# Pooling the diagonal-block buffers over `s1` and `o1`, and loading xT directly into the blocks of `zr`

A Trainium2 kernel in raw Bass, reviewed for correctness before it was run.

## The reference

~~~python
import numpy as np
import jax
import jax.numpy as jnp
def _softmax(x, axis=-1):
    return jax.nn.softmax(x, axis=axis)
def _gelu(x):
    return jax.nn.gelu(x, approximate=True)
def _silu(x):
    return jax.nn.silu(x)
def _sigmoid(x):
    return jax.nn.sigmoid(x)
def _layernorm(x, axis=-1, eps=1e-05):
    m = jnp.mean(x, axis=axis, keepdims=True)
    v = jnp.var(x, axis=axis, keepdims=True)
    return (x - m) / jnp.sqrt(v + eps)
def _scatter_add(tgt, idx, src, axis=0):
    return tgt.at[idx].add(src)
def _segment_sum(src, seg, n):
    return jax.ops.segment_sum(src, seg, n)
kernel_name = 'mk_adj_resnorm_d2_adj_r2_38c70a'
def setup_inputs(seed: int=0):
    np.random.seed(seed)
    _w = jnp.asarray
    def _rec_inputs():
        import jax
        import jax.numpy as jnp
        _gk = jax.random.key(seed)
        x = -0.0005207 + 1.001 * jax.random.normal(jax.random.fold_in(_gk, 1), (8192, 128), jnp.float32)
        _a = jax.random.bernoulli(jax.random.fold_in(_gk, 2), 0.00195312, (8192, 8192))
        _a = jnp.logical_or(_a, jnp.eye(8192, dtype=bool))
        _af = _a.astype(jnp.float32)
        _af = _af * jax.random.uniform(jax.random.fold_in(_gk, 3), (8192, 8192), jnp.float32, 0.05, 1)
        adj = _af
        return (x, adj)
    x, adj = _rec_inputs()
    def _L0_gnn_setup():
        import jax, jax.numpy as jnp
        import numpy as np
        N = 8192
        C = 128
        F = 128
        key = jax.random.key(seed)
        k1, k2, k3, k4 = jax.random.split(key, 4)
        X = jax.random.normal(k1, (N, C), dtype=jnp.float32)
        adj = jax.random.uniform(k2, (N, N), dtype=jnp.float32)
        W = jax.random.normal(k3, (C, F), dtype=jnp.float32) * 0.05
        b = jax.random.normal(k4, (F,), dtype=jnp.float32) * 0.05
        return {'X': X, 'adj': adj, 'W': W, 'b': b}
    _L0_gnn_all = _L0_gnn_setup()
    _L0_gnn_in = {k: v for k, v in _L0_gnn_all.items() if k in ('W', 'b')}
    del _L0_gnn_all
    def _L1_gnn_setup():
        import jax, jax.numpy as jnp
        import numpy as np
        EPS = 1e-06
        PN_SCALE = 1.0
        def pair_norm(x):
            x = x - jnp.mean(x, axis=0, keepdims=True)
            rownorm_mean = jnp.sqrt(jnp.mean(jnp.sum(x * x, axis=1) + EPS))
            return PN_SCALE * x / rownorm_mean
        key = jax.random.key(seed)
        k1, k2, k3, k4 = jax.random.split(key, 4)
        N, IN, OUT = (8192, 128, 128)
        x = jax.random.normal(k1, (N, IN), dtype=jnp.float32)
        adj = jax.random.uniform(k2, (N, N), dtype=jnp.float32)
        bound = float(np.sqrt(6.0 / (IN + OUT)))
        weight = jax.random.uniform(k3, (IN, OUT), dtype=jnp.float32, minval=-bound, maxval=bound)
        self_weight = jax.random.uniform(k4, (IN, OUT), dtype=jnp.float32, minval=-bound, maxval=bound)
        return {'x': x, 'adj': adj, 'weight': weight, 'self_weight': self_weight}
    _L1_gnn_all = _L1_gnn_setup()
    _L1_gnn_in = {k: v for k, v in _L1_gnn_all.items() if k in ('weight', 'self_weight')}
    del _L1_gnn_all
    return {'x': x, 'adj': adj, 'L0_gnn_W': _L0_gnn_in['W'], 'L0_gnn_b': _L0_gnn_in['b'], 'L1_gnn_weight': _L1_gnn_in['weight'], 'L1_gnn_self_weight': _L1_gnn_in['self_weight']}
def reference(x, adj, L0_gnn_W, L0_gnn_b, L1_gnn_weight, L1_gnn_self_weight):
    import jax
    import jax.numpy as jnp
    def _L0_gnn_ref(X, adj, W, b):
        import jax, jax.numpy as jnp
        import numpy as np
        N = 8192
        C = 128
        F = 128
        adj_hat = adj + jnp.eye(adj.shape[0], dtype=adj.dtype)
        d_inv_sqrt = 1.0 / jnp.sqrt(jnp.sum(adj_hat, axis=1))
        adj_norm = adj_hat * d_inv_sqrt[:, None] * d_inv_sqrt[None, :]
        out = adj_norm @ (X @ W) + b
        return jax.nn.relu(out)
    def _L1_gnn_ref(x, adj, weight, self_weight):
        import jax, jax.numpy as jnp
        import numpy as np
        EPS = 1e-06
        PN_SCALE = 1.0
        def pair_norm(x):
            x = x - jnp.mean(x, axis=0, keepdims=True)
            rownorm_mean = jnp.sqrt(jnp.mean(jnp.sum(x * x, axis=1) + EPS))
            return PN_SCALE * x / rownorm_mean
        support = x @ weight
        output = support + adj @ support
        output = output + x @ self_weight
        output = jax.nn.relu(output)
        return pair_norm(output)
    x = _layernorm(x + _L0_gnn_ref(x, adj, L0_gnn_W, L0_gnn_b), axis=-1)
    x = _layernorm(x + _L1_gnn_ref(x, adj, L1_gnn_weight, L1_gnn_self_weight), axis=-1)
    return x
_drawn_inputs = setup_inputs
def setup_inputs(seed=0):
    import zlib
    import numpy as np
    out = dict(_drawn_inputs(seed))
    spreads = {}
    factors = {}
    for name, (base, spread) in spreads.items():
        noise = np.random.default_rng([zlib.crc32(name.encode()), seed]).standard_normal(out[name].shape)
        drawn = base * np.exp(spread * noise) if base else spread * noise
        out[name] = jnp.asarray(drawn.astype(out[name].dtype))
    for name, factor in factors.items():
        out[name] = (out[name] * factor).astype(out[name].dtype)
    return out
~~~

## The kernel before

This version passed the check below.

Parts that the change does not touch are left out, as marked.

~~~python
import concourse.bass as bass
from concourse import mybir
from collections import defaultdict, deque
from contextlib import ExitStack
from dataclasses import dataclass, field
@dataclass
class Chunk:
    kind: str
    row: int
    col: int
    q: int
    layers: tuple = ()
    cached: bool = False
    act: bool = False
    summed: bool = False
    low: int = -1
    sum_with: tuple = ()
    summed_as: int = -1
    stage: int = -1
    tail: int = -1
    buf: str = ""
    load: int = -1
# ... lines 23 to 45 left out
def graph_kernel(nc, x, xT, adjT, adjN, W0, b_rows, W1, Wself, out):
    f32 = mybir.dt.float32
    f32r = mybir.dt.float32r
    ACT = mybir.ActivationFunctionType
    ALU = mybir.AluOpType
    AX = mybir.AxisListType
    P = 128
    N = x.shape[0]
    F = x.shape[1]
    assert F == P
    BLK = 1024
    NB = N // BLK
    assert NB == 8
    Q = 4
    JB = 2
    TILE = JB * BLK
    HALF = 512
    H = 2
    G = HALF // P
    BG = BLK // P
    DEEP = 4
    PLACES = 4
    QUARTER = P // 4
    EPS_LN = 1e-5
    EPS_PN = 1e-6
    L0, L1 = 0, 1
    EXTRA = {6: [(4, 5)], 7: [(5, 6), (2, 6)]}
    chunks = []
    visits = []
    def multiply_block(into, row, col, layers, visit, **more):
        for q in range(Q):
            into.append(Chunk("mul", row, col, q, layers=layers, visit=visit, **more))
# ... lines 78 to 80 left out
    TAIL = 2 * Q
# ... lines 82 to 115 left out
    for n in range(-Q, len(products)):
        if n >= 0:
            chunks.append(products[n])
        chunks += beside[n]
    def add_visit(row, layers, phase, cols, cached=False, **more):
        v = new_visit(row, layers, phase, **more)
        for c in cols:
            multiply_block(chunks, row, c, layers, v, cached=cached)
    add_visit(NB - 1, (L0,), 2, [NB - 1], cached=True, final=True)
    add_visit(2, (L0,), 2, [7])
    add_visit(6, (L0,), 2, [7], final=True)
# ... lines 127 to 131 left out
    for k in (1, 0):
        add_visit(k, (L0, L1), 2, list(range(NB - 1, k, -1)), final=True)
    both = {(c.row, c.col) for c in chunks if c.layers == (L0, L1)}
    for group in ((7, 6, 5, 4), (3, 2, 1, 0)):
        left = {row: new_visit(row, (L1,), 3, last=True) for row in group}
        for c in range(NB - 1, -1, -1):
            for row in group:
                if (row, c) not in both:
                    multiply_block(chunks, row, c, (L1,), left[row])
    DUAL_ROWS = [v.row for v in visits if v.layers == (L0, L1) and v.final]
    FINAL_ROWS = [v.row for v in visits if v.final]
    LAST_ROWS = [v.row for v in visits if v.last]
    assert sorted(FINAL_ROWS) == sorted(LAST_ROWS) == list(range(NB))
    ORDER = {row: m for m, row in enumerate(FINAL_ROWS)}
    done = [(c.layers[l], c.row, c.col, c.q) for c in chunks if c.kind == "mul" for l in range(len(c.layers))]
    assert len(done) == len(set(done)) == 2 * NB * NB * Q
    after_row0 = next(c for c in chunks if c.stage == 1)
    LOWS = 2 * JB
    slices = act_sums = dve_sums = summed = tiles = 0
    for chunk in chunks:
        if chunk.kind == "mul":
            chunk.base = slices
            slices += JB
            if chunk.summed:
                chunk.low = summed % LOWS
                summed += JB
                last_summed = slices
                tiles += 1
                chunk.summed_as = tiles
                chunk.freed = (("split", slices), ("tile", tiles))
            else:
                chunk.freed = (("multiplied", slices),)
            visits[chunk.visit].end = slices
        elif chunk.kind == "sum" and chunk.act:
            act_sums += 1
            chunk.freed = (("act", act_sums),)
        elif chunk.kind == "sum":
            dve_sums += 1
            chunk.freed = (("dve", dve_sums),)
    BORROWED = {"s34": NB - 1, "s56": NB - 1, "z67": 5, "z45": 3, "z23": 1}
    LATE = ("z67", "z45", "z23")
    FOR_LOWS = ("raw4", "raw5")
    free_buffers = deque([(f"raw{r}", ()) for r in range(4)] + [(b, ()) for b in BORROWED])
    own = False
    loads = defaultdict(int)
    phase1_last = {}
    late = False
    for chunk in chunks:
        if chunk.kind == "keep" or chunk.cached:
            continue
        phase = visits[chunk.visit].phase if chunk.kind == "mul" else 1
        if phase == 2 and not own:
            own = True
            free_buffers.extend((b, (("multiplied", last_summed),)) for b in FOR_LOWS)
        if phase == 3 and not late:
            late = True
            free_buffers.extend((b, (("split", chunk.base),)) for b in LATE)
        while phase < 3 and free_buffers[0][0] in BORROWED and (
                phase == 2 or chunk.stage > BORROWED[free_buffers[0][0]]):
            free_buffers.popleft()
        chunk.buf, chunk.after = free_buffers.popleft()
        loads[chunk.buf] += 1
        chunk.load = loads[chunk.buf]
        free_buffers.append((chunk.buf, chunk.freed))
        if phase == 1:
            phase1_last[chunk.buf] = chunk.freed
    places = [(None, 0)] * PLACES
    for chunk in chunks:
        for l in chunk.layers if chunk.kind == "mul" else ():
            key = (l, chunk.col, chunk.q)
            held = [i for i, (other, _) in enumerate(places) if other == key]
            i = held[0] if held else min(range(PLACES), key=lambda i: places[i][1])
            chunk.slots += (i,)
            chunk.fresh += (not held,)
            chunk.over += (places[i][1],)
            places[i] = (key, chunk.base + JB)
    kept_end = {(c.row, c.q): c.base + JB for c in chunks if c.cached}
    act_sums_of = [sum(1 for c in chunks if c.kind == "sum" and c.act and c.stage <= k) for k in range(NB)]
    free = {0: (), 1: (), 2: (("x1", NB * 2),), 3: (("s1", NB * 2), ("self", NB * 2))}
    l0_out = l1_out = dual_out = added_out = turn = 0
    rows_done = duals = 0
    for v in visits:
        v.done = rows_done
        if v.layers == (L0, L1):
            duals += 1
            v.closed = duals
            v.sets = {L0: 0, L1: 1}
            turn = 0
        else:
# ... lines 221 to 224 left out
        if L0 in v.layers:
# ... lines 226 to 230 left out
            if L1 in v.layers:
                dual_out += not v.added
                added_out += v.added
                v.out = added_out if v.added else dual_out
# ... lines 235 to 239 left out
        if v.final:
            rows_done += 1
    mul_chunks = [c for c in chunks if c.kind == "mul"]
    for a, b in zip(mul_chunks[0::2], mul_chunks[1::2]):
        assert a.summed == b.summed
# ... lines 245 to 263 left out
    def since_last(n):
        for at in range(n - 1, -1, -1):
            v = mul_chunks[at].visit
            if last_chunk[v] == at and visits[v].last:
                return visits[v], n - 1 - at
        return None, -1
    ctx = ExitStack()
    with ctx:
        def sb(name, shape, dt=f32):
            return ctx.enter_context(nc.sbuf_tensor(name, shape, dt))
        def pb(name):
            return ctx.enter_context(nc.psum_tensor(name, [P, HALF], f32))
        def sem(name):
            return ctx.enter_context(nc.semaphore(name))
        def twin(name, shape):
            with nc.sbuf_tensor(name + "_low", shape, f32r) as low:
                pass
            return sb(name, shape), low
        zr, zr_low = twin("zr", [P, NB * BLK])
        s1, s1_low = twin("s1", [P, NB * BLK])
        ux = sb("ux", [P, NB * BLK])
        o1, o1_low = twin("o1", [P, NB * BLK])
        raw_own = [twin(f"raw{r}", [P, TILE]) for r in range(6)]
        hi = [sb(f"hi{r}", [P, BLK], f32r) for r in range(DEEP)]
        rhi = [sb(f"rhi{r}", [P, JB * P], f32r) for r in range(PLACES)]
        rlo = [sb(f"rlo{r}", [P, JB * P], f32r) for r in range(PLACES)]
        t1 = sb("t1", [P, HALF])
        t2 = sb("t2", [P, HALF])
        w0 = sb("w0", [P, P])
        w1 = sb("w1", [P, P])
        wsum = sb("wsum", [P, P])
        ident = sb("ident", [P, P])
        quarters = sb("quarters", [P, NB])
        rows = sb("rows", [P, P])
        pick = sb("pick", [P, P + NB - 1], f32r)
        d = sb("d", [P, N // P])
        deg = sb("deg", [P, BG])
        sq = sb("sq", [P, BG])
        nw = sb("nw", [P, BG])
        own = sb("own", [P, BG])
        st = sb("st", [P, G, 6])
        mean = sb("mean", [P, G])
        rstd = sb("rstd", [P, BG])
        nbias = sb("nbias", [P, BG])
        mv = sb("mv", [P, 2])
        xT_blk = s1[:, 0:BLK]
        colsum = s1[:, BLK:2 * BLK]
        rsum = [s1[:, 2 * BLK + r * NB * BG:2 * BLK + (r + 1) * NB * BG] for r in range(2)]
        kept = o1
        BORROWED_AT = {"s34": (s1, s1_low, 3), "s56": (s1, s1_low, 5),
                       "z67": (zr, zr_low, 6), "z45": (zr, zr_low, 4), "z23": (zr, zr_low, 2)}
        raw = {f"raw{r}": raw_own[r][0][:, :] for r in range(6)}
        raw |= {b: t[:, k * BLK:k * BLK + TILE] for b, (t, _, k) in BORROWED_AT.items()}
        raw_low = {f"raw{r}": raw_own[r][1][:, :] for r in range(6)}
        raw_low |= {b: t[:, k * BLK:k * BLK + TILE] for b, (_, t, k) in BORROWED_AT.items()}
        ones = w1
        ost = w0[:, 0:H * NB * 6]
        pn_scale = deg[:, 1:2]
        pn_bias = deg[:, 2:3]
        roots = s1[:, 11 * (N // P):12 * (N // P)]
        MEAN, RSTD, TMP, BIAS = (f * (N // P) for f in (6, 7, 8, 9))
        BATCHES = ((0, 5), (5, 8))
        POOL_ROWS, ACT_ROWS, DVE_ROWS = (0, 1), (2, 3, 4, 7), (5, 6)
        STORES = (2, 0, 3, 4, 1, 5, 7, 6)
        acc = [[pb(f"acc{s}{h}") for h in range(H)] for s in range(2)]
        pA = pb("pA")
        pB = pb("pB")
        pC = pb("pC")
        pD = pb("pD")
        acc += [[pA, pB], [pC, pD]]
        sums = [pC, pD]
        loaded = {b: sem(f"loaded_{b}") for b in raw}
        kept_in = [sem(f"kept_in{q}") for q in range(Q)]
        consts_in = sem("consts_in")
        ident_zero = sem("ident_zero")
        ident_ready = sem("ident_ready")
        pick_zero = sem("pick_zero")
        setup = sem("setup")
        quarters_step = sem("quarters_step")
        hi_ready = sem("hi_ready")
        slice_split = sem("slice_split")
        slice_multiplied = sem("slice_multiplied")
        tile_summed = sem("tile_summed")
        act_summed = sem("act_summed")
        dve_summed = sem("dve_summed")
# ... lines 349 to 354 left out
        deg_root = sem("deg_root")
        xT_in = sem("xT_in")
        y_done = sem("y_done")
        z_ready = sem("z_ready")
        x_in = [sem(f"x_in{k}") for k in range(NB)]
# ... lines 360 to 392 left out
        dve_normed = sem("dve_normed")
        out_done = sem("out_done")
        raw_free = {"split": slice_split, "multiplied": slice_multiplied, "act": act_summed, "dve": dve_summed,
                    "tile": tile_summed}
        bank_free = {"row": row_summed, "l0": l0_read, "dual": dual_read, "added": dual_added, "l1": l1_read,
                     "x1": x1_ready, "s1": s1_ready, "self": self_added}
        block = ctx.enter_context(nc.Block())
        def half(t, k, h):
            return t[:, k * BLK + h * HALF:k * BLK + (h + 1) * HALF]
        def groups(ap):
            return ap.rearrange("p (g f) -> p g f", f=P)
        def landed(chunk):
            if chunk.kind == "keep" or chunk.cached:
                return kept_in[chunk.q], 16 * (chunk.row + 1)
            return loaded[chunk.buf], 16 * chunk.load
        def slice_of(chunk, j):
            if chunk.kind == "keep" or chunk.cached:
                return kept[:, chunk.q * TILE + j * BLK:chunk.q * TILE + (j + 1) * BLK]
            return raw[chunk.buf][:, j * BLK:(j + 1) * BLK]
        def low_of(chunk, j):
            if chunk.cached:
                return o1_low[:, chunk.q * TILE + j * BLK:chunk.q * TILE + (j + 1) * BLK]
            if chunk.summed:
                at = (chunk.low + j) % JB * BLK
                return raw_low[FOR_LOWS[(chunk.low + j) // JB]][:, at:at + BLK]
            return raw_low[chunk.buf][:, j * BLK:(j + 1) * BLK]
        @block.sync
        def _(sp):
            for chunk in chunks:
                if chunk.kind == "keep":
                    if chunk.row > 0:
                        sp.wait_ge(slice_multiplied, kept_end[chunk.row - 1, chunk.q])
                    sp.dma_start(kept[:, chunk.q * TILE:(chunk.q + 1) * TILE],
                                 adjT[chunk.row, chunk.col, chunk.q]).then_inc(kept_in[chunk.q], 16)
                elif chunk.buf:
                    for by, count in chunk.after:
                        sp.wait_ge(raw_free[by], count)
                    src = adjN if chunk.kind == "sum" else adjT
                    sp.dma_start(raw[chunk.buf], src[chunk.row, chunk.col, chunk.q]).then_inc(loaded[chunk.buf], 16)
            for k in STORES:
                if k in POOL_ROWS:
                    sp.wait_ge(pool_normed, POOL_ROWS.index(k) + 1)
                if k in ACT_ROWS:
                    sp.wait_ge(act_normed, ACT_ROWS.index(k) + 1)
                if k in DVE_ROWS:
                    sp.wait_ge(dve_normed, DVE_ROWS.index(k) + 1)
                sp.dma_start(out[k * BLK:(k + 1) * BLK, :].rearrange("(g p) f -> p g f", p=P),
                             groups(zr[:, k * BLK:(k + 1) * BLK])).then_inc(out_done, 16)
            sp.wait_ge(out_done, 16 * NB)
        @block.gpsimd
        def _(pool):
            pool.dma_start(w0[:, :], W0).then_inc(consts_in, 16)
            pool.dma_start(w1[:, :], W1).then_inc(consts_in, 16)
            pool.dma_start(t1[:, 0:P], Wself).then_inc(consts_in, 16)
            pool.dma_start(rows[:, :], b_rows).then_inc(consts_in, 16)
            pool.dma_start(xT_blk, xT[:, 0:BLK]).then_inc(xT_in, 16)
            pool.memset(ident[:, :], 0.0).then_inc(ident_zero, 1)
            pool.wait_ge(ident_zero, 1)
            pool.affine_select(out=ident[:, :], in_=ident[:, :], compare_op=ALU.not_equal, fill=1.0,
                               base=0, pattern=[[-1, P]], channel_multiplier=1).then_inc(ident_ready, 1)
            for k in range(1, NB):
                pool.wait_ge(y_done, k * H)
                pool.dma_start(xT_blk, xT[:, k * BLK:(k + 1) * BLK]).then_inc(xT_in, 16)
            pool.wait_ge(y_done, NB * H)
            pool.wait_ge(sums_closed, NB)
            for b in ("s34", "s56"):
                for by, count in phase1_last[b]:
                    pool.wait_ge(raw_free[by], count)
            for k in FINAL_ROWS:
                pool.dma_start(groups(s1[:, k * BLK:(k + 1) * BLK]),
                               x[k * BLK:(k + 1) * BLK, :].rearrange("(g p) f -> p g f", p=P)).then_inc(x_in[k], 16)
            pool.wait_ge(ln_ready, 1)
            for k in POOL_ROWS:
                for j in range(BG):
                    zg = zr[:, k * BLK + j * P:k * BLK + (j + 1) * P]
                    last = pool.tensor_scalar(zg, zg, s1[:, RSTD + k * BG + j:RSTD + k * BG + j + 1],
                                              s1[:, BIAS + k * BG + j:BIAS + k * BG + j + 1], ALU.mult, ALU.add)
                last.then_inc(pool_normed, 1)
        @block.scalar
        def _(act):
            S = nc.scalar
            def split_hi(chunk):
                for l, s, fresh, over in zip(chunk.layers, chunk.slots, chunk.fresh, chunk.over):
                    if not fresh:
                        continue
                    src = (zr, s1)[l]
                    if l == L0:
                        act.wait_ge(z_ready, chunk.col + 1)
                    else:
                        act.wait_ge(s1_ready, ORDER[chunk.col] * H + chunk.q // 2 + 1)
                    if over:
                        act.wait_ge(slice_multiplied, over)
                    at = chunk.col * BLK + chunk.q * JB * P
                    S.activation(rhi[s][:, :], src[:, at:at + JB * P], ACT.Copy)
                act.wait_ge(*landed(chunk))
                for j in range(JB):
                    n = chunk.base + j
                    if n >= DEEP:
                        act.wait_ge(slice_multiplied, n - DEEP + 1)
                    S.activation(hi[n % DEEP][:, :], slice_of(chunk, j), ACT.Copy).then_inc(hi_ready, 1)
            def sum_rows(chunk):
                act.wait_ge(*landed(chunk))
                for j in range(JB):
                    g = chunk.col * BG + chunk.q * JB + j
                    ins = S.activation(slice_of(chunk, j), slice_of(chunk, j), ACT.Copy,
                                       accum_out=rsum[chunk.row % 2][:, g:g + 1])
                ins.then_inc(act_summed, 1)
            def read_sums(k):
                act.wait_ge(sums_closed, k + 1)
                if k > 0:
                    act.wait_ge(deg_turned, k)
                for h in range(H):
                    ins = S.activation((t1, t2)[h][:, :], sums[h][:, :], ACT.Copy)
                ins.then_inc(sums_read, 1)
            def degree_root(k):
                act.wait_ge(deg_ready, k + 1)
                S.activation(sq[:, :], deg[:, :], ACT.Sqrt).then_inc(deg_root, 1)
            def copy_dual(v):
                act.wait_ge(slice_multiplied, v.end)
                for h in range(H):
                    ins = S.activation(half(o1, v.row, h), acc[v.sets[L1]][h][:, :], ACT.Copy)
                ins.then_inc(dual_read, 1)
            def root_var(k, h):
                g = ORDER[k] * H + h
                act.wait_ge(var_ready, g + 1)
                S.activation(sq[:, 0:G], nw[:, 0:G], ACT.Sqrt).then_inc(var_root, 1)
            def copy_x1T(k, h):
                g = ORDER[k] * H + h
                act.wait_ge(x1_turned, g + 1)
                if g > 0:
                    act.wait_ge(s1_made, g)
                S.activation(t2[:, :], pC[:, :], ACT.Copy).then_inc(x1T_ready, 1)
            def norm_x1(k, h):
                g = ORDER[k] * H + h
                act.wait_ge(norm_ready, g + 1)
                for j in range(G):
                    ins = S.activation(half(ux, k, h)[:, j * P:j * P + P], (pA, pB)[h][:, j * P:j * P + P], ACT.Identity,
                                       bias=nbias[:, h * G + j:h * G + j + 1], scale=rstd[:, h * G + j:h * G + j + 1])
                ins.then_inc(x1_ready, 1)
            def copy_s1(k, h):
                act.wait_ge(s1_made, ORDER[k] * H + h + 1)
                S.activation(half(s1, k, h), pC[:, :], ACT.Copy).then_inc(s1_ready, 1)
            def relu_o(v):
                act.wait_ge(l1_read, v.out)
                for h in range(H):
                    S.activation(half(o1, v.row, h), half(o1, v.row, h), ACT.Relu).then_inc(o_ready, 1)
            def after_rows(n):
                row, at = since_row(n)
                if row is None:
                    return
                if at == 3:
                    root_var(row, 0)
# ... lines 545 to 612 left out
        def _(dve):
            V = nc.vector
            class Chain:
                def __init__(self, s, base):
                    self.s, self.base, self.count = s, base, 0
                def __call__(self, ins):
                    self.count += 1
                    ins.then_inc(self.s, 1)
                    dve.wait_ge(self.s, self.base + self.count)
            V.memset(pick[:, :].bitcast(f32), 0.0).then_inc(pick_zero, 1)
            dve.wait_ge(pick_zero, 1)
# ... lines 624 to 632 left out
            def split_lo(chunk):
                for j in range(JB):
                    n = chunk.base + j
                    dve.wait_ge(hi_ready, n + 1)
                    if j == 0:
                        at = chunk.col * BLK + chunk.q * JB * P
                        for l, s, fresh in zip(chunk.layers, chunk.slots, chunk.fresh):
                            if fresh:
                                V.tensor_sub(rlo[s][:, :], (zr, s1)[l][:, at:at + JB * P], rhi[s][:, :].bitcast(f32))
                    V.tensor_sub(low_of(chunk, j), slice_of(chunk, j),
                                 hi[n % DEEP][:, :].bitcast(f32)).then_inc(slice_split, 1)
            def sum_rows(chunk):
                dve.wait_ge(*landed(chunk))
                g = chunk.col * BG + chunk.q * JB
                V.tensor_reduce(rsum[chunk.row % 2][:, g:g + JB],
                                raw[chunk.buf].rearrange("p (g j) -> p g j", g=JB),
                                AX.X, ALU.add).then_inc(dve_summed, 1)
            def sum_kept(chunk):
                k, q = chunk.row, chunk.q
                dve.wait_ge(*landed(chunk))
                if q == 0:
                    if k > 0:
                        dve.wait_ge(sums_closed, k)
                    V.tensor_add(colsum, slice_of(chunk, 0), slice_of(chunk, 1)).then_inc(col_step, 1)
                    return
                for j in range(JB):
                    dve.wait_ge(col_step, k * (JB * Q - 1) + q * JB + j - 1)
                    V.tensor_add(colsum, colsum, slice_of(chunk, j)).then_inc(col_step, 1)
            def newton(step, r, v, tmp):
                step(V.tensor_mul(tmp, r, r))
                step(V.tensor_mul(tmp, tmp, v))
                step(V.tensor_scalar(tmp, tmp, -0.5, 1.5, ALU.mult, ALU.add))
            DEG_STEPS = 6
            def degree(k):
                if k < NB - 1:
                    dve.wait_ge(act_summed, act_sums_of[k])
                    dve.wait_ge(dve_summed, sum(1 for c in chunks if c.kind == "sum" and not c.act and c.stage <= k))
                    V.tensor_reduce(own[:, :], rsum[k % 2][:, (k + 1) * BG:].rearrange("p (c g) -> p g c", g=BG),
                                    AX.X, ALU.add).then_inc(deg_step, 1)
                else:
                    V.memset(own[:, :], 0.0).then_inc(deg_step, 1)
                dve.wait_ge(deg_step, k * DEG_STEPS + 1)
                dve.wait_ge(deg_turned, k + 1)
                V.scalar_tensor_tensor(deg[:, :], own[:, :], 1.0, pA[:, 0:BG], ALU.add, ALU.add).then_inc(deg_ready, 1)
            def make_z(k):
                step = Chain(deg_step, k * DEG_STEPS + 1)
                dve.wait_ge(deg_root, k + 1)
                dk = d[:, k * BG:(k + 1) * BG]
                for b, rows in (("z23", (2, 3)), ("z45", (4, 5)), ("z67", (6, 7))):
                    if k in rows:
                        for by, count in phase1_last[b]:
                            dve.wait_ge(raw_free[by], count)
                step(V.reciprocal(dk, sq[:, :]))
                newton(step, dk, deg[:, :], nw[:, :])
                step(V.tensor_mul(dk, dk, nw[:, :]))
                for h in range(H):
                    dve.wait_ge(y_done, k * H + (h + 1))
                    last = V.tensor_mul(groups(half(zr, k, h)), groups((pA, pB)[h][:, :]),
                                        d[:, k * BG + h * G:k * BG + (h + 1) * G].unsqueeze(2).to_broadcast([P, G, P]))
                last.then_inc(z_ready, 1)
                assert step.count + 1 == DEG_STEPS
            def wait_l0(v):
                if L1 in v.layers:
                    dve.wait_ge(l0_closed, v.closed)
                else:
                    dve.wait_ge(slice_multiplied, v.end)
            def add_visit_up(v):
                wait_l0(v)
# ... lines 701 to 704 left out
            def moments(step, six, mean, var, tmp):
# ... lines 706 to 710 left out
                step(V.tensor_scalar(var, var, 1.0 / P, EPS_LN, ALU.mult, ALU.add))
                return V.tensor_add(var, var, tmp)
            SUM_STEPS, STATS_STEPS, ROOT_STEPS = 4, 3, 5
            UPD_STEPS = SUM_STEPS + STATS_STEPS + ROOT_STEPS
# ... lines 715 to 725 left out
            def update_sum(k, h):
                g = ORDER[k] * H + h
                p = (pA, pB)[h][:, :]
                step = Chain(upd_step, g * UPD_STEPS)
                dve.wait_ge(turned, g + 1)
                step(V.tensor_add(p, p, half(zr, k, h)))
                step(V.tensor_mul(groups(p), groups(p),
                                  d[:, k * BG + h * G:k * BG + (h + 1) * G].unsqueeze(2).to_broadcast([P, G, P])))
                step(V.tensor_add(groups(p), groups(p), rows[:, :].unsqueeze(1).to_broadcast([P, G, P])))
                dve.wait_ge(x_in[k], 16)
                step(V.scalar_tensor_tensor(p, p, 0.0, half(s1, k, h), ALU.max, ALU.add))
                assert step.count == SUM_STEPS, step.count
            def update_stats(k, h):
                g = ORDER[k] * H + h
                p = (pA, pB)[h][:, :]
                step = Chain(upd_step, g * UPD_STEPS + SUM_STEPS)
                for j in range(G):
                    last = V.bn_stats(st[:, j, :], p[:, j * P:j * P + P])
                step(last)
                moments(step, st[:, :, :], mean[:, :], nw[:, 0:G], deg[:, G:2 * G]).then_inc(var_ready, 1)
                assert step.count == STATS_STEPS, step.count
            def update_norm(k, h):
                g = ORDER[k] * H + h
                step = Chain(upd_step, g * UPD_STEPS + (SUM_STEPS + STATS_STEPS))
                dve.wait_ge(var_root, g + 1)
                r = rstd[:, h * G:(h + 1) * G]
                if g >= H:
                    dve.wait_ge(x1_ready, g - 1)
                step(V.reciprocal(r, sq[:, 0:G]))
                newton(step, r, nw[:, 0:G], deg[:, G:2 * G])
                step(V.tensor_mul(r, r, deg[:, G:2 * G]))
                V.scalar_tensor_tensor(nbias[:, h * G:(h + 1) * G], mean[:, :], -1.0, r,
                                       ALU.mult, ALU.mult).then_inc(norm_ready, 1)
                assert step.count == ROOT_STEPS, step.count
            def add_self(k, h):
                g = ORDER[k] * H + h
                dve.wait_ge(s1_made, g + 1)
                if k in DUAL_ROWS:
                    v = next(v for v in visits if v.row == k and v.layers == (L0, L1) and v.final)
                    dve.wait_ge(dual_added if v.added else dual_read, v.out)
                    ins = V.tensor_add(half(o1, k, h), half(o1, k, h), pD[:, :])
                else:
                    ins = V.tensor_copy(half(o1, k, h), pD[:, :])
                ins.then_inc(self_added, 1)
            def add_l1(v):
                dve.wait_ge(slice_multiplied, v.end)
                dve.wait_ge(self_added, (ORDER[v.row] + 1) * H)
                for h in range(H):
                    last = V.tensor_add(half(o1, v.row, h), half(o1, v.row, h), acc[v.sets[L1]][h][:, :])
                last.then_inc(l1_read, 1)
            def add_dual(v):
                dve.wait_ge(slice_multiplied, v.end)
                dve.wait_ge(dual_read, max(w.out for w in visits if w.layers == (L0, L1) and w.row == v.row and not w.final))
                for h in range(H):
                    last = V.tensor_add(half(o1, v.row, h), half(o1, v.row, h), acc[v.sets[L1]][h][:, :])
                last.then_inc(dual_added, 1)
            def stats_o(k):
                m = LAST_ROWS.index(k)
                for h in range(H):
                    g = m * H + h
                    dve.wait_ge(o_ready, g + 1)
                    V.bn_stats(w0[:, g * 6:(g + 1) * 6], half(o1, k, h)).then_inc(o_stats, 1)
            def after_rows(n):
                row, at = since_row(n)
                if row is None:
                    return
                if at == 0:
                    v = visits[mul_chunks[n - 1].visit]
# ... lines 794 to 854 left out
            def add_x1(k):
                for h in range(H):
                    dve.wait_ge(o_turned, k * H + (h + 1))
                    V.tensor_add(half(zr, k, h), (pA, pB)[h][:, :], half(ux, k, h)).then_inc(o_added, 1)
                for h in range(H):
                    dve.wait_ge(o_added, k * H + (h + 1))
# ... lines 861 to 891 left out
        def _(pe):
            T = nc.tensor
            closed = [0]
            def add_sums(chunk):
                pe.wait_ge(*landed(chunk))
                pe.wait_ge(sums_read, closed[0])
                to = pick[:, NB - 1 - chunk.row:NB - 1 - chunk.row + QUARTER].bitcast(f32)
                for t in range(JB * H):
# ... lines 900 to 904 left out
            def multiply(chunk):
                v = visits[chunk.visit]
                for j in range(JB):
# ... lines 908 to 910 left out
                    for l, s in zip(chunk.layers, chunk.slots):
                        banks = acc[v.sets[l]]
                        opens = chunk.opens and j == 0
                        for by, count in v.waits[l] if opens else ():
                            pe.wait_ge(bank_free[by], count)
                        a, b = rhi[s][:, j * P:(j + 1) * P], rlo[s][:, j * P:(j + 1) * P]
                        for h in range(H):
# ... lines 918 to 926 left out
                        if end and chunk.layers == (L0, L1) and l == L0:
                            last.then_inc(l0_closed, 1)
                    last.then_inc(slice_multiplied, 1)
            def close_sums(k):
                pe.wait_ge(col_step, (k + 1) * (JB * Q - 1))
                for h in range(H):
                    wide = P if k == 0 else QUARTER
                    at = 0 if k == 0 else h * QUARTER
                    last = T.matmul(sums[h][at:at + wide, :], pick[:, NB - 1 - k:NB - 1 - k + wide].bitcast(f32),
                                    colsum[:, h * HALF:(h + 1) * HALF],
                                    start=(k == 0), stop=True, skip_group_check=True)
                last.then_inc(sums_closed, 1)
                closed[0] = k + 1
            def turn_degree(k):
                pe.wait_ge(sums_read, k + 1)
                if k > 0:
                    pe.wait_ge(z_ready, k)
                for g in range(BG):
                    last = T.matmul(pA[:, g:g + 1], (t1, t2)[g // G][:, g % G * P:g % G * P + P], quarters[:, k:k + 1],
                                    start=True, stop=True)
                last.then_inc(deg_turned, 1)
            def first_product(k):
                pe.wait_ge(deg_ready, k + 1)
                pe.wait_ge(xT_in, k * 16 + 16)
                for h in range(H):
                    for g in range(G):
                        at = h * HALF + g * P
                        last = T.matmul((pA, pB)[h][:, g * P:g * P + P], xT_blk[:, at:at + P], w0[:, :],
                                        start=True, stop=True)
                    last.then_inc(y_done, 1)
            def turn(src, dst):
                for j in range(G):
                    last = T.transpose(dst[:, j * P:j * P + P], src[:, j * P:j * P + P], ident[:, :])
                return last
            def turn_sum(k, h):
                pe.wait_ge(row_summed, ORDER[k] * H + h + 1)
                turn((t1, t2)[h], (pA, pB)[h]).then_inc(turned, 1)
            def turn_x1(k, h):
                g = ORDER[k] * H + h
                pe.wait_ge(x1_ready, g + 1)
# ... lines 967 to 977 left out
            def after_rows(n):
                row, at = since_row(n)
                if row is None:
                    return
                if at == 0:
                    turn_sum(row, 0)
# ... lines 984 to 1013 left out
            for k in range(NB):
                for h in range(H):
                    pe.wait_ge(o_normed, k * H + (h + 1))
                    if k > 0:
                        pe.wait_ge(o_added, k * H + (h - 1))
                    turn((t1, t2)[h], (pA, pB)[h]).then_inc(o_turned, 1)
def kernel(x, adj, L0_gnn_W, L0_gnn_b, L1_gnn_weight, L1_gnn_self_weight):
    import numpy as np
# ... lines 1022 to 1043 left out
    args = [nc.dram_tensor(f"in_{name}", a.shape, f32, kind="ExternalInput").ap() for name, a in arrays.items()]
    out = nc.dram_tensor("out", (n, f), f32, kind="ExternalOutput").ap()
# ... lines 1046 to 1049 left out
~~~

## The change

The four fixed slots in `o1` for the kept diagonal blocks go away. A kept chunk now takes any buffer from the free list and returns it when its cached multiply is done, so `s1` and `o1` can supply seven borrowed tiles to the phase-1 loads. The single `xT_blk` staging block is removed as well: each block of xT is loaded into the block of `zr` that its own z will later overwrite. xT can then be prefetched without waiting for the preceding product, and `colsum` and `rsum` move down to the start of `s1`.

~~~diff
--- before.py
+++ after.py
@@ -147,8 +147,9 @@
     assert len(done) == len(set(done)) == 2 * NB * NB * Q
     after_row0 = next(c for c in chunks if c.stage == 1)
     LOWS = 2 * JB
     slices = act_sums = dve_sums = summed = tiles = 0
+    keeper = {(c.row, c.q): c for c in chunks if c.kind == "keep"}
     for chunk in chunks:
         if chunk.kind == "mul":
             chunk.base = slices
             slices += JB
@@ -160,25 +161,31 @@
                 chunk.summed_as = tiles
                 chunk.freed = (("split", slices), ("tile", tiles))
             else:
                 chunk.freed = (("multiplied", slices),)
+            if chunk.cached:
+                keeper[chunk.row, chunk.q].freed = chunk.freed
             visits[chunk.visit].end = slices
         elif chunk.kind == "sum" and chunk.act:
             act_sums += 1
             chunk.freed = (("act", act_sums),)
         elif chunk.kind == "sum":
             dve_sums += 1
             chunk.freed = (("dve", dve_sums),)
-    BORROWED = {"s34": NB - 1, "s56": NB - 1, "z67": 5, "z45": 3, "z23": 1}
+    IN_S1, IN_O1 = ("s23", "s45", "s67"), ("o01", "o23", "o45", "o67")
+    BORROWED = {b: NB - 1 for b in IN_S1 + IN_O1} | {"z67": 5, "z45": 3, "z23": 1}
     LATE = ("z67", "z45", "z23")
     FOR_LOWS = ("raw4", "raw5")
     free_buffers = deque([(f"raw{r}", ()) for r in range(4)] + [(b, ()) for b in BORROWED])
     own = False
     loads = defaultdict(int)
     phase1_last = {}
     late = False
     for chunk in chunks:
-        if chunk.kind == "keep" or chunk.cached:
+        if chunk.cached:
+            keep = keeper[chunk.row, chunk.q]
+            chunk.buf, chunk.load = keep.buf, keep.load
+            free_buffers.append((keep.buf, keep.freed))
             continue
         phase = visits[chunk.visit].phase if chunk.kind == "mul" else 1
         if phase == 2 and not own:
             own = True
@@ -191,9 +198,10 @@
             free_buffers.popleft()
         chunk.buf, chunk.after = free_buffers.popleft()
         loads[chunk.buf] += 1
         chunk.load = loads[chunk.buf]
-        free_buffers.append((chunk.buf, chunk.freed))
+        if chunk.kind != "keep":
+            free_buffers.append((chunk.buf, chunk.freed))
         if phase == 1:
             phase1_last[chunk.buf] = chunk.freed
     places = [(None, 0)] * PLACES
     for chunk in chunks:
@@ -204,9 +212,8 @@
             chunk.slots += (i,)
             chunk.fresh += (not held,)
             chunk.over += (places[i][1],)
             places[i] = (key, chunk.base + JB)
-    kept_end = {(c.row, c.q): c.base + JB for c in chunks if c.cached}
     act_sums_of = [sum(1 for c in chunks if c.kind == "sum" and c.act and c.stage <= k) for k in range(NB)]
     free = {0: (), 1: (), 2: (("x1", NB * 2),), 3: (("s1", NB * 2), ("self", NB * 2))}
     l0_out = l1_out = dual_out = added_out = turn = 0
     rows_done = duals = 0
@@ -305,13 +312,12 @@
         mean = sb("mean", [P, G])
         rstd = sb("rstd", [P, BG])
         nbias = sb("nbias", [P, BG])
         mv = sb("mv", [P, 2])
-        xT_blk = s1[:, 0:BLK]
-        colsum = s1[:, BLK:2 * BLK]
-        rsum = [s1[:, 2 * BLK + r * NB * BG:2 * BLK + (r + 1) * NB * BG] for r in range(2)]
-        kept = o1
-        BORROWED_AT = {"s34": (s1, s1_low, 3), "s56": (s1, s1_low, 5),
+        colsum = s1[:, 0:BLK]
+        rsum = [s1[:, BLK + r * NB * BG:BLK + (r + 1) * NB * BG] for r in range(2)]
+        BORROWED_AT = {"s23": (s1, s1_low, 2), "s45": (s1, s1_low, 4), "s67": (s1, s1_low, 6),
+                       "o01": (o1, o1_low, 0), "o23": (o1, o1_low, 2), "o45": (o1, o1_low, 4), "o67": (o1, o1_low, 6),
                        "z67": (zr, zr_low, 6), "z45": (zr, zr_low, 4), "z23": (zr, zr_low, 2)}
         raw = {f"raw{r}": raw_own[r][0][:, :] for r in range(6)}
         raw |= {b: t[:, k * BLK:k * BLK + TILE] for b, (t, _, k) in BORROWED_AT.items()}
         raw_low = {f"raw{r}": raw_own[r][1][:, :] for r in range(6)}
@@ -332,9 +338,8 @@
         pD = pb("pD")
         acc += [[pA, pB], [pC, pD]]
         sums = [pC, pD]
         loaded = {b: sem(f"loaded_{b}") for b in raw}
-        kept_in = [sem(f"kept_in{q}") for q in range(Q)]
         consts_in = sem("consts_in")
         ident_zero = sem("ident_zero")
         ident_ready = sem("ident_ready")
         pick_zero = sem("pick_zero")
@@ -401,31 +406,20 @@
             return t[:, k * BLK + h * HALF:k * BLK + (h + 1) * HALF]
         def groups(ap):
             return ap.rearrange("p (g f) -> p g f", f=P)
         def landed(chunk):
-            if chunk.kind == "keep" or chunk.cached:
-                return kept_in[chunk.q], 16 * (chunk.row + 1)
             return loaded[chunk.buf], 16 * chunk.load
         def slice_of(chunk, j):
-            if chunk.kind == "keep" or chunk.cached:
-                return kept[:, chunk.q * TILE + j * BLK:chunk.q * TILE + (j + 1) * BLK]
             return raw[chunk.buf][:, j * BLK:(j + 1) * BLK]
         def low_of(chunk, j):
-            if chunk.cached:
-                return o1_low[:, chunk.q * TILE + j * BLK:chunk.q * TILE + (j + 1) * BLK]
             if chunk.summed:
                 at = (chunk.low + j) % JB * BLK
                 return raw_low[FOR_LOWS[(chunk.low + j) // JB]][:, at:at + BLK]
             return raw_low[chunk.buf][:, j * BLK:(j + 1) * BLK]
         @block.sync
         def _(sp):
             for chunk in chunks:
-                if chunk.kind == "keep":
-                    if chunk.row > 0:
-                        sp.wait_ge(slice_multiplied, kept_end[chunk.row - 1, chunk.q])
-                    sp.dma_start(kept[:, chunk.q * TILE:(chunk.q + 1) * TILE],
-                                 adjT[chunk.row, chunk.col, chunk.q]).then_inc(kept_in[chunk.q], 16)
-                elif chunk.buf:
+                if not chunk.cached:
                     for by, count in chunk.after:
                         sp.wait_ge(raw_free[by], count)
                     src = adjN if chunk.kind == "sum" else adjT
                     sp.dma_start(raw[chunk.buf], src[chunk.row, chunk.col, chunk.q]).then_inc(loaded[chunk.buf], 16)
@@ -444,19 +438,21 @@
             pool.dma_start(w0[:, :], W0).then_inc(consts_in, 16)
             pool.dma_start(w1[:, :], W1).then_inc(consts_in, 16)
             pool.dma_start(t1[:, 0:P], Wself).then_inc(consts_in, 16)
             pool.dma_start(rows[:, :], b_rows).then_inc(consts_in, 16)
-            pool.dma_start(xT_blk, xT[:, 0:BLK]).then_inc(xT_in, 16)
+            pool.dma_start(zr[:, 0:BLK], xT[:, 0:BLK]).then_inc(xT_in, 16)
             pool.memset(ident[:, :], 0.0).then_inc(ident_zero, 1)
             pool.wait_ge(ident_zero, 1)
             pool.affine_select(out=ident[:, :], in_=ident[:, :], compare_op=ALU.not_equal, fill=1.0,
                                base=0, pattern=[[-1, P]], channel_multiplier=1).then_inc(ident_ready, 1)
             for k in range(1, NB):
-                pool.wait_ge(y_done, k * H)
-                pool.dma_start(xT_blk, xT[:, k * BLK:(k + 1) * BLK]).then_inc(xT_in, 16)
+                if k % 2 == 0:
+                    for by, count in phase1_last[f"z{k}{k + 1}"]:
+                        pool.wait_ge(raw_free[by], count)
+                pool.dma_start(zr[:, k * BLK:(k + 1) * BLK], xT[:, k * BLK:(k + 1) * BLK]).then_inc(xT_in, 16)
             pool.wait_ge(y_done, NB * H)
             pool.wait_ge(sums_closed, NB)
-            for b in ("s34", "s56"):
+            for b in IN_S1:
                 for by, count in phase1_last[b]:
                     pool.wait_ge(raw_free[by], count)
             for k in FINAL_ROWS:
                 pool.dma_start(groups(s1[:, k * BLK:(k + 1) * BLK]),
@@ -508,8 +504,12 @@
                 act.wait_ge(deg_ready, k + 1)
                 S.activation(sq[:, :], deg[:, :], ACT.Sqrt).then_inc(deg_root, 1)
             def copy_dual(v):
                 act.wait_ge(slice_multiplied, v.end)
+                if v.closed == 1:
+                    for b in IN_O1:
+                        for by, count in phase1_last[b]:
+                            act.wait_ge(raw_free[by], count)
                 for h in range(H):
                     ins = S.activation(half(o1, v.row, h), acc[v.sets[L1]][h][:, :], ACT.Copy)
                 ins.then_inc(dual_read, 1)
             def root_var(k, h):
@@ -677,12 +677,8 @@
             def make_z(k):
                 step = Chain(deg_step, k * DEG_STEPS + 1)
                 dve.wait_ge(deg_root, k + 1)
                 dk = d[:, k * BG:(k + 1) * BG]
-                for b, rows in (("z23", (2, 3)), ("z45", (4, 5)), ("z67", (6, 7))):
-                    if k in rows:
-                        for by, count in phase1_last[b]:
-                            dve.wait_ge(raw_free[by], count)
                 step(V.reciprocal(dk, sq[:, :]))
                 newton(step, dk, deg[:, :], nw[:, :])
                 step(V.tensor_mul(dk, dk, nw[:, :]))
                 for h in range(H):
@@ -759,8 +755,12 @@
                 assert step.count == ROOT_STEPS, step.count
             def add_self(k, h):
                 g = ORDER[k] * H + h
                 dve.wait_ge(s1_made, g + 1)
+                if g == 0:
+                    for b in IN_O1:
+                        for by, count in phase1_last[b]:
+                            dve.wait_ge(raw_free[by], count)
                 if k in DUAL_ROWS:
                     v = next(v for v in visits if v.row == k and v.layers == (L0, L1) and v.final)
                     dve.wait_ge(dual_added if v.added else dual_read, v.out)
                     ins = V.tensor_add(half(o1, k, h), half(o1, k, h), pD[:, :])
@@ -950,9 +950,9 @@
                 pe.wait_ge(xT_in, k * 16 + 16)
                 for h in range(H):
                     for g in range(G):
                         at = h * HALF + g * P
-                        last = T.matmul((pA, pB)[h][:, g * P:g * P + P], xT_blk[:, at:at + P], w0[:, :],
+                        last = T.matmul((pA, pB)[h][:, g * P:g * P + P], zr[:, k * BLK + at:k * BLK + at + P], w0[:, :],
                                         start=True, stop=True)
                     last.then_inc(y_done, 1)
             def turn(src, dst):
                 for j in range(G):
~~~

## The check

The check is the build for the chip, then a run in the instruction-level simulator with its race detector on. The run must end, and the outputs must be finite and agree with the reference within bounds. The ways it can end:

A. it passes
B. a data race: two accesses to the same memory (SBUF, PSUM or DRAM) that nothing orders, a PSUM bank conflict among them
C. a semaphore race: a wait that different increments can meet, or an increment or clear that is not ordered with a wait and can change what the wait sees
D. deadlock or hang: instructions wait on each other for ever, whether the build finds the cycle, the simulator stops, or the run times out
E. NaN or inf turns up in an output or on the way
F. wrong values: finite, but they differ from the reference by more than the check allows
G. a read of memory that was never written or still holds another tile's data, or an access out of bounds
H. the build refuses the kernel: no space, an operand or instruction that the hardware rules do not allow, or a check of the builder such as low-precision accumulation
I. the chip stops the program with an error

## The review, before the run

**Kept chunks.** `keeper[chunk.row, chunk.q].freed = chunk.freed` is set in the first pass, so the allocation pass sees the cached multiply's count. `phase1_last` takes the same value. DVE's `sum_kept` read precedes that multiply through `col_step`, `sums_closed`, `deg_ready` and `z_ready`. The low half is written in place through `raw_low[chunk.buf]`, and every borrowed tile has a twin. Safe.

**Free list.** There are 14 buffers at the start. Even with two generations of four keeps held, the four raw, three `s` and four `o` tiles leave three. The list is never empty. Stage 0 appears to load more than 14 chunks, so every borrowed name gets a `phase1_last` entry. In phase 2 each borrowed tile is dropped when it reaches the head.

**`s1`.** `colsum` covers 0 to 1024 and `rsum` covers 1024 to 1152. `s23` starts at 2048, so nothing overlaps. Before x overwrites `s1`, the pool waits for `y_done`, `sums_closed` and every entry of `IN_S1`. That includes row 7's keep, which is released by its own cached multiply. That multiply does not need x, so there is no cycle.

**`o1`.** The first writers are `copy_dual` (`if v.closed == 1`) and `add_self` (`if g == 0`). Both wait for all of `IN_O1`. Later writers follow in program order or through `dual_read` and `self_added`.

**`zr` data.** Blocks 2, 4 and 6 are loaded after `phase1_last` of `z23`, `z45` and `z67`. Blocks 3, 5 and 7 follow in pool order. PE reads half h before `y_done` reaches `k * H + h + 1`, and `make_z` writes that half only after that count. Dropping the waits in `make_z` is sound, provided PE's `xT_in` wait really stands for load k.

**Deadlock.** The z tiles accept only stages up to 5, 3 and 1. A keep in one of them is released by a cached multiply that should precede `first_product` of the first z block in that tile. This rests on keep chunks carrying their stage, which is set in lines not shown. A small doubt remains.

**`xT_in`, the least trusted place.** Before, `pool.wait_ge(y_done, k * H)` stood ahead of load k. PE had consumed load k-1 by then, so only one DMA was in flight on the semaphore.

That wait is gone. Load 0 is issued with `.then_inc(xT_in, 16)`. The memset and affine_select of `ident` follow, then load 1 with the same increment. `k % 2 == 0` is false for k=1, so no wait stands there. Nothing on the pool waits for load 0 to complete.

PE's `first_product(0)` waits with `pe.wait_ge(xT_in, k * 16 + 16)`, that is for 16, while 32 may arrive from two unordered DMAs. Load 1's increments can meet that wait while `zr[:, 0:BLK]` is still being written. Loads 2 and 3 repeat this for the wait at 48, loads 4 and 5 at 80, and loads 6 and 7 at 112. The waits before the even loads concern the borrowed tiles and need not follow the previous product.

The Trainium skill's page "DMA: Bandwidth & Descriptors" says that DMAs on one queue are not ordered in completion. It also says that two in flight on one semaphore can fill an intermediate count between them. Elsewhere the kernel avoids this: `x_in` has one semaphore per block and `loaded` one per buffer.

The fault is in what the wait proves; the total is right. If the simulator completes pool DMAs in order the values would still be correct, so only the race detector stands between this and a pass.

**Numerics.** The operands and the order of products are unchanged.

Chances: A 22%, B 6%, C 61%, D 6%, E 1%, F 1%, G 1%, H 2%, I 0%.

Forecast: C

## The result

The version failed with a semaphore race.

~~~text
SemaphoreRace: PE (I-8195) waits for semaphore $135 xT_in >= 16, which can be met by Pool (I-1236) (incremented it to 16) and also by Pool (I-1242) (incremented it to 32): on hardware the wait may pass after either.
~~~

## The repair

A later version passed the same check. Against the failing version:

~~~diff
--- before.py
+++ after.py
@@ -352,19 +352,19 @@
         act_summed = sem("act_summed")
         dve_summed = sem("dve_summed")
         col_step = sem("col_step")
         sums_closed = sem("sums_closed")
         sums_read = sem("sums_read")
         deg_turned = sem("deg_turned")
         deg_step = sem("deg_step")
         deg_ready = sem("deg_ready")
         deg_root = sem("deg_root")
-        xT_in = sem("xT_in")
+        xT_in = [sem(f"xT_in{k}") for k in range(NB)]
         y_done = sem("y_done")
         z_ready = sem("z_ready")
         x_in = [sem(f"x_in{k}") for k in range(NB)]
         l0_closed = sem("l0_closed")
         l0_read = sem("l0_read")
         dual_read = sem("dual_read")
         dual_added = sem("dual_added")
         l1_read = sem("l1_read")
         row_summed = sem("row_summed")
@@ -433,28 +433,28 @@
                 sp.dma_start(out[k * BLK:(k + 1) * BLK, :].rearrange("(g p) f -> p g f", p=P),
                              groups(zr[:, k * BLK:(k + 1) * BLK])).then_inc(out_done, 16)
             sp.wait_ge(out_done, 16 * NB)
         @block.gpsimd
         def _(pool):
             pool.dma_start(w0[:, :], W0).then_inc(consts_in, 16)
             pool.dma_start(w1[:, :], W1).then_inc(consts_in, 16)
             pool.dma_start(t1[:, 0:P], Wself).then_inc(consts_in, 16)
             pool.dma_start(rows[:, :], b_rows).then_inc(consts_in, 16)
-            pool.dma_start(zr[:, 0:BLK], xT[:, 0:BLK]).then_inc(xT_in, 16)
+            pool.dma_start(zr[:, 0:BLK], xT[:, 0:BLK]).then_inc(xT_in[0], 16)
             pool.memset(ident[:, :], 0.0).then_inc(ident_zero, 1)
             pool.wait_ge(ident_zero, 1)
             pool.affine_select(out=ident[:, :], in_=ident[:, :], compare_op=ALU.not_equal, fill=1.0,
                                base=0, pattern=[[-1, P]], channel_multiplier=1).then_inc(ident_ready, 1)
             for k in range(1, NB):
                 if k % 2 == 0:
                     for by, count in phase1_last[f"z{k}{k + 1}"]:
                         pool.wait_ge(raw_free[by], count)
-                pool.dma_start(zr[:, k * BLK:(k + 1) * BLK], xT[:, k * BLK:(k + 1) * BLK]).then_inc(xT_in, 16)
+                pool.dma_start(zr[:, k * BLK:(k + 1) * BLK], xT[:, k * BLK:(k + 1) * BLK]).then_inc(xT_in[k], 16)
             pool.wait_ge(y_done, NB * H)
             pool.wait_ge(sums_closed, NB)
             for b in IN_S1:
                 for by, count in phase1_last[b]:
                     pool.wait_ge(raw_free[by], count)
             for k in FINAL_ROWS:
                 pool.dma_start(groups(s1[:, k * BLK:(k + 1) * BLK]),
                                x[k * BLK:(k + 1) * BLK, :].rearrange("(g p) f -> p g f", p=P)).then_inc(x_in[k], 16)
             pool.wait_ge(ln_ready, 1)
@@ -941,19 +941,19 @@
                 pe.wait_ge(sums_read, k + 1)
                 if k > 0:
                     pe.wait_ge(z_ready, k)
                 for g in range(BG):
                     last = T.matmul(pA[:, g:g + 1], (t1, t2)[g // G][:, g % G * P:g % G * P + P], quarters[:, k:k + 1],
                                     start=True, stop=True)
                 last.then_inc(deg_turned, 1)
             def first_product(k):
                 pe.wait_ge(deg_ready, k + 1)
-                pe.wait_ge(xT_in, k * 16 + 16)
+                pe.wait_ge(xT_in[k], 16)
                 for h in range(H):
                     for g in range(G):
                         at = h * HALF + g * P
                         last = T.matmul((pA, pB)[h][:, g * P:g * P + P], zr[:, k * BLK + at:k * BLK + at + P], w0[:, :],
                                         start=True, stop=True)
                     last.then_inc(y_done, 1)
             def turn(src, dst):
                 for j in range(G):
                     last = T.transpose(dst[:, j * P:j * P + P], src[:, j * P:j * P + P], ident[:, :])
~~~

## Why

**The fault.** All eight xT loads count on one semaphore, and the change removed what kept them one at a time. Load 0 is `pool.dma_start(zr[:, 0:BLK], xT[:, 0:BLK]).then_inc(xT_in, 16)`. The loop then issues loads 1 to 7 with the same `.then_inc(xT_in, 16)`. PE waits in `first_product(k)` with `pe.wait_ge(xT_in, k * 16 + 16)`.

**Before.** `pool.wait_ge(y_done, k * H)` stood ahead of load k. `y_done` reaches `k * H` only after `first_product(k - 1)`, which itself follows PE's wait for `xT_in` at 16·k. So load k was issued only after loads 0 to k-1 had landed and PE had passed its wait for load k-1.

That one line did two jobs. It kept `xT_blk` from being overwritten while PE read it, and it kept two loads from counting on `xT_in` at once. Giving each load its own block of `zr` removes only the first need.

**After.** The waits that remain in the loop stand under `if k % 2 == 0`, so load 1 has none. Between loads 0 and 1 stand only the memset of `ident`, a wait on `ident_zero` and the `affine_select`. None of these waits for load 0 to land.

**The message.** The threshold 16 equals `k * 16 + 16` only for k = 0, so the waiter is `first_product(0)`. The first increment on `xT_in` in code order is load 0's and the second is load 1's. This fits Pool I-1236 bringing the count to 16 and Pool I-1242 bringing it to 32. Both may be outstanding at the wait, so a count of 16 does not show which load landed. PE's other wait there, `deg_ready`, does not depend on load 0 in any line printed.

**The repair.** `xT_in = [sem(f"xT_in{k}") for k in range(NB)]` gives each load its own semaphore. The two `then_inc` lines use `xT_in[0]` and `xT_in[k]`, and PE waits with `pe.wait_ge(xT_in[k], 16)`. Each semaphore now receives 16 once in all, so 16 means that load k has landed completely. This cures the ordering fault and keeps the prefetch.

All the changed lines belong to this one cure. The rest of the change (pooled buffers, the `IN_O1` waits, the shorter `make_z`) is untouched, and the repaired version passed the check with it.

Restoring `pool.wait_ge(y_done, k * H)` ahead of each load should also order the increments, at the price of the prefetch (not run).

**Not settled.** The tool names only the wait at 16. By the code, the waits at 48, 80 and 112 have the same weakness, since loads 3, 5 and 7 directly follow 2, 4 and 6. Whether loads 2, 4 and 6 can also overlap the one before depends on the `phase1_last` counts, which are not printed. No run shows a wrong output from the failing version.

## On a chip

It could do harm: the Trainium skill's page "DMA: Bandwidth & Descriptors" says that two DMAs in flight on one semaphore can fill an intermediate count between them and reports stale data read that way on trn2, so PE could multiply a block of `zr` that is only partly loaded. By the code the margin for block 0 is probably wide, since PE also waits for `deg_ready`, which follows all of stage 0's sums, but nothing guarantees it. No chip run is shown.

## The review in hindsight

The forecast was right, for the right cause and the right wait. The deciding step was to ask what the deleted line had ordered beyond its buffer: "PE had consumed load k-1 by then, so only one DMA was in flight on the semaphore." The review then saw that k = 1 meets no wait and set the count of 16 against a possible 32. It also separated the correct total from what an intermediate count proves, and pointed to `x_in`, which has one semaphore per block, the form the repair took.

The proviso on `make_z`, "provided PE's `xT_in` wait really stands for load k", tied the removed DVE waits to the same spot. The repair makes that proviso true. The remaining doubt about a deadlock through kept chunks in the z tiles came to nothing, since the repaired version passed with that allocation unchanged.

## What to carry to other kernels

When a buffer is split so that loads can run ahead, list everything the deleted wait ordered: it may also have kept increments on a shared semaphore one at a time. For a wait on an intermediate count of DMA increments, check that no later DMA on that semaphore can be issued before the counted ones have landed, as the deleted wait ensured here; otherwise give each load in flight its own semaphore. A wait for the full total, such as `sp.wait_ge(out_done, 16 * NB)`, does not have this weakness.
